# A change to a kernel

A Trainium2 kernel in raw Bass. Each change is traced through the code before it is run; then its result is given, and at the end why.

## The inputs

From the reference program:

~~~python
kernel_name = 'mk_vit_tower_d1_tok_img256_r4_a581df'
~~~

The reference program's inputs, by name, type and shape:

~~~text
x: float32 [16, 3, 224, 224]
L0_tok_W_embed: float32 [192, 64]
L0_tok_b_embed: float32 [64]
L0_tok_W_gcn: float32 [3, 64, 64]
L0_tok_b_gcn: float32 [3, 64]
L0_tok_W_out: float32 [64, 64]
L0_tok_b_out: float32 [64]
L0_tok_edge_index: int32 [2, 3024]
L0_attn_Win: float32 [64, 64]
L0_attn_bin_: float32 [64]
L0_attn_Wout: float32 [64, 64]
L0_attn_bout: float32 [64]
L0_attn_A: float32 [4, 64, 64]
L0_attn_Bm: float32 [4, 64, 64]
L0_attn_Cm: float32 [4, 64, 64]
L0_attn_Dm: float32 [4, 64, 64]
L0_ffn_attention_mask: float32 [8, 1, 1, 1024]
L0_ffn_wr: float32 [64, 1]
L0_ffn_br: float32 [1]
L0_ffn_w1: float32 [64, 256]
L0_ffn_b1: float32 [256]
L0_ffn_w2: float32 [256, 64]
L0_ffn_b2: float32 [64]
~~~

## The kernel

This version passes the check below. Parts that the changes do not touch are left out, as marked.

~~~python
from contextlib import ExitStack
import concourse.bass as bass
from concourse import mybir
F32 = mybir.dt.float32
BF16 = mybir.dt.bfloat16
I32 = mybir.dt.int32
ALU = mybir.AluOpType
ACT = mybir.ActivationFunctionType
AX = mybir.AxisListType
NB = 16
NP = NB // 2
HP = NP // 2
GRID = 28
N = GRID * GRID
TT = 112
NT = N // TT
HN = N // 2
CH = 64
LC = 28
NCH = N // LC
NG = 3
NL = 4
# ... lines 23 to 26 left out
QB = CH + 1
LEVELS = 5
KK = N // 2 - 1
UNITS = 2 * NT
# ... lines 31 to 40 stand in the diff
          c_ident, c_tri, c_sum, c_pos, c_digit, c_edges, c_band, c_deg, out):
    ctx = ExitStack()
    with ctx:
        def sb(name, shape, dt=F32):
            return ctx.enter_context(nc.sbuf_tensor(name, shape, dt))
        def sem(name):
            return ctx.enter_context(nc.semaphore(name))
        PS = ctx.enter_context(nc.psum_tensor("PS", [128, 8, 512], F32))
        TOK = NT * NB * CH
        UC = sb("UC", [128, NP, N])
        UCF = UC[:, :, :].rearrange("p g n -> p (g n)")
        BIG = sb("BIG", [128, 2 * TOK])
        T = BIG[0:TT, 0:TOK].rearrange("p (k b c) -> p k b c", k=NT, b=NB)
        RES = BIG[0:TT, TOK:].rearrange("p (k b c) -> p k b c", k=NT, b=NB)
        HW = BIG[0:TT, 0:TOK].rearrange("p (k g m) -> p k g m", k=NT, g=NP)
# ... lines 56 to 58 left out
        CM = sb("CM", [128, NT * N])
# ... lines 60 to 79 left out
        XTB = sb("XTB", [128, 2 * 3 * HN])
# ... lines 81 to 86 left out
        GEL = XTB[0:TT, 0:1024].rearrange("p (s c) -> p s c", s=2)
        R = sb("R", [128, NL, LC, QB])
        RF = R[:, :, :, :].rearrange("p l q c -> p (l q c)")
        W1 = RF[:, 0:512].rearrange("p (q m) -> p q m", q=4)
        W2 = RF[:, 512:1024].rearrange("p (q m) -> p q m", q=4)
        WR = RF[:, 1024:2048].rearrange("p (g d b) -> p g d b", g=NP, d=8)
# ... lines 93 to 101 left out
        SUMM = sb("SUMM", [128, 129])
# ... lines 103 to 107 left out
        WL = sb("WL", [128, 3, 128])
        BIAS = sb("BIAS", [128, 10])
        BROW = sb("BROW", [TT, 5, CH])
# ... lines 111 to 122 left out
        WROW = CM[:, 0:N]
# ... lines 124 to 127 left out
        CNT = sb("CNT", [128, 2])
        PREF = sb("PREF", [128, 2], I32)
        WTOK = sb("WTOK", [TT, NT, NB])
        GEB = sb("GEB", [TT, 2, NT, NB], BF16)
        GSUM = sb("GSUM", [TT, NB])
# ... lines 133 to 139 left out
        wr_set = sem("wr_set")
        zeroed = sem("zeroed")
# ... lines 142 to 172 left out
        tok_ev = sem("tok_ev")
        gel_used = sem("gel_used")
        t_ready = sem("t_ready")
        tp_mm = sem("tp_mm")
        uc_ready = sem("uc_ready")
        toep = sem("toep")
        taps_in = sem("taps_in")
# ... lines 180 to 187 left out
        mean_set = sem("mean_set")
        t_ready_p = sem("t_ready_p")
        res_b = sem("res_b")
        r_mm = sem("r_mm")
        cnt_rd = sem("cnt_rd")
        rad_mm = sem("rad_mm")
        msk_rd = sem("msk_rd")
        msk_mm = sem("msk_mm")
        f_mm = sem("f_mm")
# ... lines 197 to 202 stand in the diff
        prep, level_end = [], []
        def bank():
            return PS[:, 4 + len(prep) % 4, :]
        def product(mms, copies, after):
# ... lines 207 to 211 left out
        def layers(ap):
            return ap.rearrange("p (l c) -> p l c", l=NL)
        def blocks(dst, src):
            return [(dst(slice(64 * a, 64 * a + 64), a), src(slice(64 * a, 64 * a + 64))) for a in range(2)]
        def build_prep():
            b = bank()
            product([(b[0:64, l:l + 1], PAR[:, 2, l, 0:64], ONES[0:64, 128:129]) for l in range(NL)],
                    [(Q[l][:, 0, CH:QB], b[0:64, l:l + 1]) for l in range(NL)], -1)
            b = bank()
            product([(b[0:64, 64 * l:64 * l + 64], PAR[:, 0, l, 0:64], IDENT[0:64, 0:64]) for l in range(NL)],
# ... lines 222 to 280 left out
        def prep_level(i):
            lo = level_end[i - 1] if 0 < i <= len(level_end) else 0
# ... lines 283 to 287 left out
        halves = [slice(0, 64), slice(64, 128)]
# ... lines 289 to 294 left out
        par_loads += [(WIO[:, j, 64 * a:64 * a + 64], w) for j, w in enumerate((w_in, w_out)) for a in range(2)]
        wts_loads = [(POS[:, :], c_pos)]
        for s in halves:
            wts_loads += [
                (WE[s, :, s], w_embed.rearrange("(c q) m -> q c m", c=3)), (BIAS[s, 0:1], b_embed.unsqueeze(1)),
                (WG[s, :, s], w_gcn.rearrange("l c m -> c l m")), (BIAS[s, 1:4], b_gcn.rearrange("l c -> c l")),
                (WL[s, 0, s], w_tok), (BIAS[s, 4:8], b1.rearrange("(q c) -> c q", c=64)), (BIAS[s, 9:10], wr),
            ]
        late_loads = [
            (tri_f, c_tri), (SUMM[:, :], c_sum), (DIG[:, :], c_digit),
            (BROW[:, 0, :], b_tok.partition_broadcast(TT)), (BROW[:, 1, :], b_in.partition_broadcast(TT)),
            (BROW[:, 2, :], b_out.partition_broadcast(TT)), (BROW[:, 3, :], b2.partition_broadcast(TT)),
# ... lines 307 to 313 stand in the diff
                eng.wait_ge(t_ready_p, (2 * q + h) * (NT - DVE_N) + k - DVE_N + 1)
        ACT_E, DVE_E, POOL_E = [0, 2], [1], [3]
        def permuted(eng, e):
            n = e // 4
            if e % 4 in ACT_E:
                eng.wait_ge(perm_a, 2 * n + ACT_E.index(e % 4) + 1)
            elif e % 4 in DVE_E:
# ... lines 321 to 323 left out
        def permute(eng, copy, e, done):
# ... lines 325 to 329 left out
            copy(XP[:, e % 4, :, :].rearrange("p g (a j) -> p g a j", a=16),
                 src[:, GH * (e % 2):GH * (e % 2) + GH]).then_inc(done, 1)
        @block.sync
        def _(sp):
# ... lines 334 to 343 left out
            sp.wait_ge(zeroed, 1)
# ... lines 345 to 350 left out
            for l in range(NL):
                if l > 0:
                    sp.wait_ge(sconv_mm, 2 * l)
                else:
                    sp.wait_ge(zeroed, 3)
                    sp.wait_ge(pre_ev, NPREP)
                for a, s in enumerate(halves):
                    sp.dma_start(RW[s, :, 64 * a:64 * a + 64], R[s, l, :, 0:CH]).then_inc(taps_in, 16)
            sp.wait_ge(zeroed, 4)
# ... lines 360 to 362 left out
            for g in range(NP):
                sp.wait_ge(o_done, g + 1)
                for a in range(2):
                    sp.dma_start(out_v[:, :, 2 * g + a, :], T[:, :, 2 * g + a, :]).then_inc(stored, 16)
            sp.wait_ge(stored, 16 * NB)
        @block.tensor
        def _(pe):
            mm = nc.tensor.matmul
# ... lines 371 to 377 left out
            pe.wait_ge(zeroed, 2)
            pe.wait_ge(flag_mm, 1)
            mm(PS[0:1, 5, 0:1], ONES[0:EP, 0:1], NE_[:, 0:1], start=True, stop=True).then_inc(flag_mm, 1)
# ... lines 381 to 449 left out
            def hidden(l):
                for h in range(2):
                    if l > 0:
                        pe.wait_ge(h_ready, (l - 1) * NP + HP * (h + 1))
# ... lines 454 to 461 left out
            def aggregate(l, sparse):
                for g in range(NP):
                    n = l * NP + g
                    pe.wait_ge(hw_ev, l * UNITS + (g // HP + 1) * NT)
                    if n >= 2:
                        pe.wait_ge(agg_sc, n - 1)
                    for s in range(2):
                        started = False
                        for k in range(NT):
                            lo, hi = (max(TT * k - GRID, HN * s), min(TT * k + TT + GRID, HN * s + HN)) if sparse else \
# ... lines 472 to 474 left out
                            w = BAND[:, lo - TT * k + GRID:hi - TT * k + GRID] if sparse else ADJ[:, k, lo:hi]
                            last = mm(PS[:, 4 + 2 * (n % 2) + s, lo - HN * s:hi - HN * s], HW[:, k, g, :], w,
# ... lines 477 to 485 left out
            def tok_stage(s, w, h, ready):
                for k in range(NT):
                    n = s * UNITS + h * NT + k
                    ready(k)
                    if n >= 2:
                        pe.wait_ge(tok_ev, n - 1)
                    for g in range(HP):
                        last = mm(PS[0:TT, n % 2, 128 * g:128 * g + 128], UC[:, HP * h + g, TT * k:TT * k + TT],
                                  w, start=True, stop=True)
# ... lines 495 to 503 stand in the diff
                        pe.wait_ge(uc_ready, n - 1)
                    for g in range(HP):
                        last = nc.tensor.transpose(PS[:, 2 + n % 2, TT * g:TT * g + TT],
                                                   T[:, k, 8 * h + 2 * g:8 * h + 2 * g + 2, :], IDENT[0:TT, 0:TT])
# ... lines 508 to 523 stand in the diff
                    last = mm(PS[:, 6, 0:TT], RW[:, p, :], UCF[:, HP * N * h + LC - 1 - p:HP * N * (h + 1):LC],
                              start=(p == 0), stop=(p == LC - 1))
                    if p == LC - 1:
                        last.then_inc(sconv_mm, 1)
            def output_taps(s, p0, p1):
                l, h = s // 2, s % 2
                for p in range(p0, min(p1, LC)):
                    if p == 0:
                        pe.wait_ge(toep, l + 1)
                        if s > 1:
                            pe.wait_ge(zt_ev, s - 1)
                    last = mm(PS[0:64, 4 + h, 0:TT], RZ[:, p, 0:64], UCF[:, HP * N * h + LC - 1 - p:HP * N * (h + 1):LC],
# ... lines 536 to 538 left out
            def scan(s, r):
                sh = 1 << (r - 1)
                pe.wait_ge(scan_ev, (LEVELS + 1) * s + r)
                o = PS[:, 6 + r % 2, 0:TT].rearrange("p (g c) -> p g c", g=HP)
                mm(o, IDENT[:, :], SC[:, (r - 1) % 2, :, 1:LC + 1], start=True, stop=True)
                mm(o[:, :, sh:LC], SWS[:, s // 2, r - 1, :], SC[:, (r - 1) % 2, :, 1:LC + 1 - sh],
                   start=False, stop=True, skip_group_check=True).then_inc(scan_mm, 1)
            def z_states(s):
                pe.wait_ge(scan_ev, (LEVELS + 1) * (s + 1))
                mm(PS[0:64, 4 + s % 2, 0:TT], SWO[:, s // 2, :], SXF, start=False, stop=True,
                   skip_group_check=True).then_inc(z_mm, 1)
            def z_tokens(s):
                pe.wait_ge(z_ev, s + 1)
                zv = ZS[:, :, :].rearrange("p a (g k c) -> p c k g a", g=HP, c=4)
                for c in range(4):
                    last = mm(PS[0:TT, 4 + s % 2, 128:128 + 8 * NT], EJ[:, c, :], zv[:, c], start=(c == 0), stop=(c == 3))
                last.then_inc(zt_mm, 1)
            def advance(s):
                for r in range(1, LEVELS + 1):
# ... lines 558 to 568 stand in the diff
                pe.wait_ge(tok_ev, n - 1)
                for g in range(HP):
# ... lines 571 to 596 stand in the diff
                o = PS[0:TT, 7, 0:NT * NB].rearrange("p (k b) -> p k b", k=NT)
                mm(o, TRI[:, 0:TT], GEB[:, 1, :, :], start=True, stop=True)
                for k in range(NT - 1):
                    mm(o[:, k + 1:NT, :], TRI[:, TT:2 * TT],
                       GEB[:, 1, k:k + 1, :].broadcast_to([TT, NT - 1 - k, NB]), start=False, stop=True,
                       skip_group_check=True)
                mm(o, TRI[:, TT:2 * TT], GSB[:, :].unsqueeze(1).broadcast_to([TT, NT, NB]), start=False, stop=True,
                   skip_group_check=True).then_inc(msk_mm, 1)
            def up(g, q):
                for s in range(2):
                    n = 8 * g + 2 * q + s
# ... lines 608 to 614 stand in the diff
                n = 2 * g + s
# ... lines 616 to 656 stand in the diff
                if e + 2 < HALVES and (e + 2) % 4 in ACT_E:
                    permute(act, nc.scalar.copy, e + 2, perm_a)
                if e < 0:
# ... lines 660 to 662 left out
                for q in (0, 2):
                    act.wait_ge(emb_t, 3 * e + q + 1)
                    n = 5 if q < 2 else 4
                    nc.scalar.copy(XT[:, e % 2, :, 5 * q:5 * q + n, :],
                                   PS[:, q, 0:84 * n].rearrange("p (g c i) -> p c g i", g=n, c=3)).then_inc(emb_tv, 1)
            for l in range(NG):
                for g in range(NP):
                    n = l * NP + g
                    act.wait_ge(agg_sc, n + 1)
                    nc.scalar.activation(UC[:, g, :], AGG[:, n % 2, :], ACT.Relu,
# ... lines 673 to 686 stand in the diff
                else:
                    act.wait_ge(scan_mm, LEVELS * s + r)
                src = PS[:, 6 + r % 2, 0:TT].rearrange("p (g c) -> p g c", g=HP)
                if r < LEVELS:
                    nc.scalar.copy(SC[:, r % 2, :, 1:LC + 1], src).then_inc(scan_ev, 1)
                else:
                    nc.scalar.copy(SX[:, :, 1:LC], src[:, :, 0:LC - 1]).then_inc(scan_ev, 1)
            def z_out(s):
                act.wait_ge(z_mm, s + 1)
                for a in range(2):
                    rows = slice(32 * a, 32 * a + 32)
                    ins = nc.scalar.copy(ZS[rows, a, :], PS[rows, 4 + s % 2, 0:TT])
                ins.then_inc(z_ev, 1)
            def z_tokens(s):
                act.wait_ge(zt_mm, s + 1)
                if s > 1:
                    act.wait_ge(tok_ev, 2 * UNITS + (s - 1) * NT)
                nc.scalar.copy(ZT[:, s % 2, :, :].rearrange("p k b -> p (k b)"),
                               PS[0:TT, 4 + s % 2, 128:128 + 8 * NT]).then_inc(zt_ev, 1)
            def advance(s):
# ... lines 707 to 717 stand in the diff
                act.wait_ge(tok_mm, n + 1)
                if u >= 2:
                    act.wait_ge(gel_used, u - 1)
                for b in range(8):
                    ins = nc.scalar.activation(GEL[:, n % 2, CH * b:CH * b + CH], PS[0:TT, n % 2, CH * b:CH * b + CH],
                                               ACT.Gelu, bias=ZT[:, s % 2, k, b:b + 1])
# ... lines 724 to 737 stand in the diff
                for q in range(4):
                    for s in range(2):
                        n = 8 * g + 2 * q + s
# ... lines 741 to 750 stand in the diff
            def link(ins):
                chain[0] += 1
                ins.then_inc(pool_ch, 1)
                pool.wait_ge(pool_ch, chain[0])
            g_ = nc.gpsimd
            g_.memset(ONES[:, 0:128], 1.0)
            g_.memset(ONES[:, 128:129], 1.0 / CH)
            g_.memset(WE[:, :, :], 0.0)
            g_.memset(WG[:, :, :], 0.0)
            link(g_.memset(WL[:, :, :], 0.0))
            g_.memset(BIAS[:, :], 0.0).then_inc(zeroed, 1)
            pool.wait_ge(zeroed, 1)
# ... lines 763 to 765 left out
            g_.tensor_copy(II[:, 0:64], IDENT[0:64, 0:64])
            g_.tensor_copy(II[:, 64:128], IDENT[0:64, 0:64])
            for a in range(2):
                g_.tensor_scalar(CEN[:, 64 * a:64 * a + 64], IDENT[0:64, 0:64], -1.0 / CH, None, ALU.add)
# ... lines 770 to 782 left out
            g_.memset(TRI[:, TT:2 * TT], 1.0).then_inc(zeroed, 1)
            for e in range(HALVES):
                if e % 4 in POOL_E:
                    permute(pool, g_.tensor_copy, e, perm_p)
                if e == 3:
                    pool.wait_ge(perm_p, 1)
                    pool.wait_ge(late_in, 16 * len(late_loads))
                    link(g_.tensor_copy(TRI[:, 0:TT], tri_f))
# ... lines 791 to 794 left out
            with nc.gpsimd.If(other_graph > 0):
                g_.memset(EYEW[:, :], 0.0).then_inc(pool_gen, 1)
                pool.wait_ge(pool_gen, 1)
                g_.affine_select(out=EYEW[:, :], in_=EYEW[:, :], compare_op=ALU.not_equal, fill=1.0, base=N,
                                 pattern=[[-1, 2 * N]], channel_multiplier=1).then_inc(pool_gen, 1)
                pool.wait_ge(pool_gen, 2)
                g_.iota(IOTA[:, :], pattern=[[1, N]], base=0, channel_multiplier=0,
                        allow_small_or_imprecise_dtypes=True).then_inc(eye_set, 1)
                pool.wait_ge(eye_set, 1)
            pool.wait_ge(agg_mm, NG * NP)
            pool.wait_ge(h_ready, NG * NP)
            link(g_.memset(RZ[:, :, :], 0.0))
# ... lines 807 to 813 stand in the diff
                    link(g_.tensor_tensor(t, src[:, k, 8 * h:8 * h + 8, :], mean, ALU.subtract))
                    g_.tensor_tensor(t, t, rstd, ALU.mult).then_inc(t_ready_p, 1)
            for h in range(2):
                norm(0, h, RES)
                pool.wait_ge(t_ready, (h + 1) * DVE_N)
                rv = RES[:, :, 8 * h:8 * h + 8, :]
# ... lines 820 to 855 stand in the diff
            v_ = nc.vector
            def link(ins):
                chain[0] += 1
                ins.then_inc(dve_ch, 1)
                dve.wait_ge(dve_ch, chain[0])
            def rsqrt(v, y, t, link=link):
                link(v_.tensor_scalar(t.bitcast(I32), v.bitcast(I32), 1, None, ALU.logical_shift_right))
                link(v_.tensor_scalar(y.bitcast(I32), t.bitcast(I32), -1.0, float(0x5f3759df), ALU.mult, ALU.add))
                for _ in range(3):
                    link(v_.scalar_tensor_tensor(out=t, in0=y, scalar=-0.5, in1=y, op0=ALU.mult, op1=ALU.mult))
                    link(v_.tensor_tensor(t, t, v, ALU.mult))
                    link(v_.scalar_tensor_tensor(out=y, in0=t, scalar=1.5, in1=y, op0=ALU.add, op1=ALU.mult))
# ... lines 868 to 877 left out
            v_.tensor_reduce(NE_[:, 0:1], EC_GRID.bitcast(F32), AX.X, ALU.add).then_inc(flag_mm, 1)
# ... lines 879 to 888 left out
            def embedded(e):
                dve.wait_ge(emb_mm, e + 1)
                cols = slice(GH * (e % 2), GH * (e % 2) + GH)
                v_.scalar_tensor_tensor(out=UC[:, e // 2, :].rearrange("p (i g) -> p g i", i=GRID)[:, cols, :],
                                        in0=PS[:, 3, 0:HN].rearrange("p (g i) -> p g i", g=GH), scalar=BIAS[:, 0:1],
                                        in1=POS[:, :].rearrange("p (i g) -> p g i", i=GRID)[:, cols, :],
                                        op0=ALU.add, op1=ALU.add).then_inc(emb_ev, 1)
# ... lines 896 to 914 left out
            with nc.vector.If(other_graph > 0):
# ... lines 916 to 922 left out
                for s in range(2):
# ... lines 924 to 930 left out
                    for k in range(NT):
                        v_.tensor_copy(ADJ[:, k, HN * s:HN * s + HN], PS[0:TT, k, 0:HN]).then_inc(adj_ev, 1)
# ... lines 933 to 935 left out
            for l in range(NG):
                for h in range(2):
                    for k in range(NT):
                        n = l * UNITS + h * NT + k
                        dve.wait_ge(hw_mm, n + 1)
                        if h == 0 and k == 0 and l > 0:
                            dve.wait_ge(agg_mm, l * NP)
                        v_.tensor_scalar(HW[:, k, HP * h:HP * h + HP, :].rearrange("p g m -> p (g m)"), PS[0:TT, n % 2, :],
                                         DG[:, 1, k:k + 1], None, ALU.mult).then_inc(hw_ev, 1)
                for g in range(NP):
                    n = l * NP + g
# ... lines 947 to 950 left out
                    v_.tensor_tensor(AGG[:, n % 2, :].rearrange("p (s j) -> p s j", s=2), PS[:, b0:b0 + 2, 0:HN],
                                     DROW[:, :].rearrange("p (s j) -> p s j", s=2), ALU.mult).then_inc(agg_sc, 1)
            def norm(q, h, src, ready, twice=False):
# ... lines 954 to 960 stand in the diff
                me, mo = ST[:, h, :, 1], ST[:, h, :, 4]
                diff, var, tmp, eps_var = LNS[:, 0, :], LNS[:, 1, :], LNS[:, 2, :], LNS[:, 5, :]
                v_.tensor_tensor(diff, me, mo, ALU.subtract)
                v_.tensor_tensor(LNS[:, 3, :], me, mo, ALU.add)
                link(v_.tensor_tensor(tmp, ST[:, h, :, 2], ST[:, h, :, 5], ALU.add))
                v_.tensor_scalar(MEAN[:, h, :], LNS[:, 3, :], 0.5, None, ALU.mult)
                v_.tensor_tensor(LNS[:, 4, :], diff, diff, ALU.mult)
                link(v_.tensor_scalar(tmp, tmp, 1.0 / CH, None, ALU.mult))
                link(v_.scalar_tensor_tensor(out=var, in0=LNS[:, 4, :], scalar=0.25, in1=tmp, op0=ALU.mult, op1=ALU.add))
                link(v_.tensor_scalar(eps_var, var, EPS, None, ALU.add))
                rsqrt(eps_var, RSTD[:, h, :], tmp)
                if twice:
                    link(v_.tensor_tensor(tmp, RSTD[:, h, :], RSTD[:, h, :], ALU.mult))
                    link(v_.tensor_tensor(tmp, tmp, var, ALU.mult))
                    link(v_.tensor_scalar(eps_var, tmp, EPS, None, ALU.add))
                    rsqrt(eps_var, LNS[:, 3, :], tmp)
                    link(v_.tensor_tensor(RSTD[:, h, :], RSTD[:, h, :], LNS[:, 3, :], ALU.mult))
                v_.tensor_copy(LNS[:, 3, 0:1], LNS[:, 4, 0:1]).then_inc(mean_set, 1)
                mean, rstd = (v[:, h, 0:8 * DVE_N].rearrange("p (k b) -> p k b", b=8).unsqueeze(3)
                              .broadcast_to([TT, DVE_N, 8, CH]) for v in (MEAN, RSTD))
                t = T[:, 0:DVE_N, 8 * h:8 * h + 8, :]
                link(v_.tensor_tensor(t, src[:, 0:DVE_N, 8 * h:8 * h + 8, :], mean, ALU.subtract))
                for k in range(DVE_N):
                    v_.tensor_tensor(t[:, k], t[:, k], rstd[:, k], ALU.mult).then_inc(t_ready, 1)
            def row(j):
                return BROW[:, j, :].unsqueeze(1).broadcast_to([TT, 8, CH])
            def from_psum(s, h, dst, other):
                for k in range(NT):
                    n = s * UNITS + h * NT + k
                    dve.wait_ge(tok_mm, n + 1)
                    v_.tensor_tensor(dst[:, k, 8 * h:8 * h + 8, :], PS[0:TT, n % 2, :].rearrange("p (b c) -> p b c", b=8),
                                     other(k), ALU.add).then_inc(tok_ev, 1)
# ... lines 993 to 1002 stand in the diff
                    diag = bass.AP(tensor=flat.tensor, offset=flat.offset + LC + 32 * a,
                                   ap=[list(flat.ap[0]), [ZW - 1, LC], [1, LC]])
# ... lines 1005 to 1021 stand in the diff
                link(v_.tensor_tensor(KEY[:, 3:4], KEY[:, 2:3], key, ALU.bitwise_xor))
            def radix(r):
                sh = RADIX[r]
                tail = r == len(RADIX) - 1
                link(v_.tensor_tensor(KEY[:, 0:1], PREF[:, 0:1], DIG[:, r:r + 1], ALU.bitwise_or))
                threshold(KEY[:, 0:1])
                link(v_.tensor_scalar(JUNK, WROW, KEY[:, 3:4].bitcast(F32), 0.0, ALU.is_ge, ALU.add, accum_out=CNT[:, 0:1]))
                v_.tensor_scalar(CNT[:, 1:2], CNT[:, 0:1], SUMM[:, 128:129], 0.5 if tail else 1.0, ALU.is_ge,
# ... lines 1030 to 1036 stand in the diff
            def mask_rows():
                threshold(PREF[:, 0:1])
                thr = KEY[0:NB, 3:4].bitcast(F32)
                v_.tensor_scalar(GTR, WROW[0:NB, :], thr, None, ALU.is_gt)
# ... lines 1041 to 1049 stand in the diff
                o = PS[0:TT, 7, 0:NT * NB].rearrange("p (k b) -> p k b", k=NT)
# ... lines 1051 to 1093 stand in the diff
def _shape_constants():
    import numpy as np
    pos = np.arange(N, dtype=np.float32)[:, None]
    div = np.exp(np.arange(0, CH, 2, dtype=np.float32) * np.float32(-np.log(10000.0) / CH)).astype(np.float32)
    ang = (pos * div).astype(np.float32).astype(np.float64)
    pe = np.zeros((N, CH), np.float32)
# ... lines 1100 to 1102 left out
    same = np.equal(np.arange(128)[:, None] % NB, np.arange(128)[None, :] % NB).astype(np.float32)
    d = (np.arange(128) // NB).astype(np.int64)[:, None]
    digit = np.concatenate([(d << s if s else d & 3) for s in RADIX], 1)
    reach = np.where(d == 0, 0, KK).astype(np.float32)
    digit[:NB] = 0x00800000
    digit = (digit & 0xFFFFFFFF).astype(np.uint32).view(np.int32)
# ... lines 1109 to 1146 left out
~~~

## The check

Each version is built for the chip and then run in the instruction-level simulator with its race detector on. The run must end, and the outputs must be finite and agree with the reference within bounds. A version can fail by a data race, a semaphore race, a deadlock, NaN or inf, wrong values, a read of memory that it has not written, or a refusal by the build. The simulator fills memory that was never written with NaN and refuses most reads of bytes that still belong to an earlier tile.

## Change 1, to the kernel above

~~~diff
--- before.py
+++ after.py
@@ -31,10 +31,13 @@
 EPS = 1e-5
 RADIX = [29, 26, 23, 20, 17, 14, 11, 8, 5, 2, 0]
 BW = TT + 2 * GRID
-YB0 = 2
+YB0 = 4
 HALVES = 2 * NP
 GH = GRID // 2
+MASK_BANK = [2, 3, 6]
+FIRST = 3
 STEPS = 2 * NL
+ORDER = {(4, 1): (5, 0), (5, 0): (4, 1)}
 DVE_N = 5
 def tower(nc, x, w_embed, b_embed, w_gcn, b_gcn, w_tok, b_tok, edges, w_in, b_in, w_out, b_out,
           A, B, C, D, wr, br, w1, b1, w2, b2,
@@ -197,6 +200,9 @@
         f_ev = sem("f_ev")
         y_mm = sem("y_mm")
         y_ev = sem("y_ev")
+        y_b = sem("y_b")
+        w_mm = sem("w_mm")
+        w_ev = sem("w_ev")
         o_done = sem("o_done")
         stored = sem("stored")
         block = ctx.enter_context(nc.Block())
@@ -307,7 +313,10 @@
             (BROW[:, 4, :], b2.partition_broadcast(TT)),
             (BIAS[:, 8:9], br.partition_broadcast(128)),
         ]
+        def turned(r, h):
+            return (2 * h + r) * NT if r < 2 else r * UNITS + h * NT
         def normed(eng, q, h, k):
+            q, h = ORDER.get((q, h), (q, h))
             if k < DVE_N:
                 eng.wait_ge(t_ready, (2 * q + h) * DVE_N + k + 1)
             else:
@@ -495,9 +504,9 @@
                     last.then_inc(tok_mm, 1)
             def transposes(r, h, k0=0, k1=NT):
                 for k in range(k0, k1):
-                    n = r * UNITS + h * NT + k
+                    n = turned(r, h) + k
                     if r == 1:
-                        pe.wait_ge(tok_ev, n + 1)
+                        pe.wait_ge(tok_ev, UNITS + h * NT + k + 1)
                     else:
                         normed(pe, max(r - 1, 0), h, k)
                     if n >= 2:
@@ -508,16 +517,16 @@
                     last.then_inc(tp_mm, 1)
             for h in range(2):
                 tok_stage(0, WL[:, 0, :], h, lambda k: pe.wait_ge(h_ready, (NG - 1) * NP + HP * (h + 1)))
-            for h in range(2):
+            def mixer_input(h):
                 transposes(0, h)
-                tok_stage(1, WL[:, 1, :], h, lambda k: pe.wait_ge(uc_ready, h * NT + k + 1))
-            for h in range(2):
+                tok_stage(1, WL[:, 1, :], h, lambda k: pe.wait_ge(uc_ready, turned(0, h) + k + 1))
                 transposes(1, h)
+            mixer_input(0)
             def state_taps(s, p0, p1):
                 l, h = s // 2, s % 2
                 for p in range(p0, min(p1, LC)):
                     if p == 0:
-                        pe.wait_ge(uc_ready, (l + 1) * UNITS + (h + 1) * NT)
+                        pe.wait_ge(uc_ready, turned(l + 1, h) + NT)
                         pe.wait_ge(taps_in, 32 * (l + 1))
                         if s > 0:
                             pe.wait_ge(scan_ev, (LEVELS + 1) * s)
@@ -558,11 +567,7 @@
                     output_taps(s, 6 * r - 6, 6 * r)
                     scan(s, r)
                 z_states(s)
-                if s > 0:
-                    transposes((s - 1) // 2 + 2, (s - 1) % 2, 0, 2)
                 z_tokens(s)
-                if s > 0:
-                    transposes((s - 1) // 2 + 2, (s - 1) % 2, 2, NT)
             def direct(s, k):
                 l, h = s // 2, s % 2
                 n = 2 * UNITS + s * NT + k
@@ -571,26 +576,41 @@
                     last = mm(PS[0:TT, n % 2, 128 * g:128 * g + 128], UC[:, HP * h + g, TT * k:TT * k + TT],
                               SWD[:, l, :, :], start=True, stop=True)
                 last.then_inc(tok_mm, 1)
+            def project(h, k):
+                w = h * NT + k
+                pe.wait_ge(uc_ready, turned(5, h) + k + 1)
+                if w >= 2:
+                    pe.wait_ge(w_ev, w - 1)
+                for g in range(HP):
+                    last = mm(PS[0:TT, 6 + w % 2, 128 * g:128 * g + 128], UC[:, HP * h + g, TT * k:TT * k + TT],
+                              WL[:, 2, :], start=True, stop=True)
+                last.then_inc(w_mm, 1)
             state_taps(0, 0, LC)
             advance(0)
+            mixer_input(1)
             for s in range(STEPS):
+                last_step = s + 1 == STEPS
                 for k in range(NT):
                     direct(s, k)
-                    if s + 1 < STEPS:
-                        state_taps(s + 1, 4 * k, 4 * k + 4)
-                if s + 1 < STEPS:
+                    if s > 0 and k < 3:
+                        transposes((s - 1) // 2 + 2, (s - 1) % 2, (0, 2, 5)[k], (2, 5, NT)[k])
+                    if not last_step:
+                        lo, hi = (4 * k, 4 * k + 4) if s == 0 else (7 * (k - 3), 7 * (k - 2))
+                        state_taps(s + 1, max(lo, 0), max(hi, 0))
+                    elif k >= 3:
+                        project(0, 2 * (k - 3))
+                        if 2 * (k - 3) + 1 < NT:
+                            project(0, 2 * (k - 3) + 1)
+                if not last_step:
                     advance(s + 1)
-            tok_stage(6, WL[:, 2, :], 0, lambda k: pe.wait_ge(uc_ready, 5 * UNITS + k + 1))
-            transposes(5, 1)
-            tok_stage(6, WL[:, 2, :], 1, lambda k: pe.wait_ge(uc_ready, 5 * UNITS + NT + k + 1))
             def radix(r):
                 pe.wait_ge(cnt_rd, r + 1)
-                mm(PS[:, 6, 0:1], SUMM[:, 0:128], CNT[:, 1:2], start=True, stop=True).then_inc(rad_mm, 1)
+                mm(PS[:, 7, 0:1], SUMM[:, 0:128], CNT[:, 1:2], start=True, stop=True).then_inc(rad_mm, 1)
             def masks():
                 pe.wait_ge(msk_rd, 1)
                 for v, row in enumerate((WROW[0:NB, :], GTR, EQR)):
                     for k in range(NT):
-                        last = nc.tensor.transpose(PS[0:TT, 4 + v, NB * k:NB * k + NB], row[:, TT * k:TT * k + TT],
+                        last = nc.tensor.transpose(PS[0:TT, MASK_BANK[v], NB * k:NB * k + NB], row[:, TT * k:TT * k + TT],
                                                    IDENT[0:NB, 0:NB])
                 last.then_inc(msk_mm, 1)
                 pe.wait_ge(msk_rd, 2)
@@ -608,7 +628,7 @@
                     if n >= 2:
                         pe.wait_ge(f_ev, n - 1)
                     else:
-                        pe.wait_ge(tok_ev, 7 * UNITS)
+                        pe.wait_ge(tok_ev, 6 * UNITS)
                     mm(PS[:, n % 2, 0:HN], W1[:, q, :], UC[:, g, HN * s:HN * s + HN],
                        start=True, stop=True).then_inc(f_mm, 1)
             def down(g, s):
@@ -616,41 +636,44 @@
                 pe.wait_ge(f_ev, 8 * g + 8)
                 if n >= 2:
                     pe.wait_ge(y_ev, n - 1)
-                if n < 2:
-                    pe.wait_ge(uc_ready, 7 * UNITS - NT)
                 for k in range(4 * s, min(4 * s + 4, NT)):
                     for q in range(4):
                         last = mm(PS[0:TT, YB0 + s, 128 * (k - 4 * s):128 * (k - 4 * s) + 128],
                                   HID[:, g % 2, q, TT * k:TT * k + TT], W2[:, q, :], start=(q == 0), stop=(q == 3))
                 last.then_inc(y_mm, 1)
+            def pair(g, part):
+                if part < 2:
+                    up(g, 2 * part)
+                    up(g, 2 * part + 1)
+                else:
+                    down(g, part - 2)
             transposes(6, 0)
             pe.wait_ge(mlp_in, 16 * 4)
-            pe.wait_ge(uc_ready, 6 * UNITS + NT)
-            for q in range(4):
-                up(0, q)
+            pe.wait_ge(uc_ready, turned(6, 0) + NT)
+            for g in range(FIRST):
+                for part in range(4):
+                    pair(g, part)
+                if g == 0:
+                    transposes(5, 1)
+                    for k in range(NT):
+                        project(1, k)
             transposes(6, 1)
             pe.wait_ge(uc_ready, 7 * UNITS)
             pe.wait_ge(wr_set, 1)
             for s in range(2):
                 for g in range(NP):
-                    last = mm(PS[:, 4 + s, 0:HN], WR[:, g, :, :].rearrange("p d b -> p (d b)"), UC[:, g, HN * s:HN * s + HN],
+                    last = mm(PS[:, 6 + s, 0:HN], WR[:, g, :, :].rearrange("p d b -> p (d b)"), UC[:, g, HN * s:HN * s + HN],
                               start=(g == 0), stop=(g == NP - 1))
             last.then_inc(r_mm, 1)
             r = 0
-            for g in range(NP):
+            for g in range(FIRST, NP):
                 for part in range(4):
-                    if part < 2:
-                        if g > 0:
-                            up(g, 2 * part)
-                            up(g, 2 * part + 1)
-                    else:
-                        down(g, part - 2)
+                    pair(g, part)
                     if r < len(RADIX):
                         radix(r)
-                        r += 1
                     elif r == len(RADIX):
                         masks()
-                        r += 1
+                    r += 1
         @block.scalar
         def _(act):
             for e in range(-2, HALVES):
@@ -673,14 +696,13 @@
                                          bias=BIAS[:, 1 + l:2 + l]).then_inc(h_ready, 1)
             def to_uc(r, h, k0=0, k1=NT):
                 for k in range(k0, k1):
-                    n = r * UNITS + h * NT + k
+                    n = turned(r, h) + k
                     act.wait_ge(tp_mm, n + 1)
                     nc.scalar.copy(UC[:, HP * h:HP * h + HP, TT * k:TT * k + TT],
                                    PS[:, 2 + n % 2, 0:HP * TT].rearrange("p (g t) -> p g t", g=HP))\
                         .then_inc(uc_ready, 1)
-            for r in range(2):
-                for h in range(2):
-                    to_uc(r, h)
+            to_uc(0, 0)
+            to_uc(1, 0)
             def scan(s, r):
                 if r == 0:
                     act.wait_ge(sconv_mm, s + 1)
@@ -707,11 +729,7 @@
                 for r in range(LEVELS + 1):
                     scan(s, r)
                 z_out(s)
-                if s > 0:
-                    to_uc((s - 1) // 2 + 2, (s - 1) % 2, 0, 2)
                 z_tokens(s)
-                if s > 0:
-                    to_uc((s - 1) // 2 + 2, (s - 1) % 2, 2, NT)
             def gelu(s, k):
                 n = 2 * UNITS + s * NT + k
                 u = s * NT + k
@@ -724,14 +742,16 @@
                 ins.then_inc(tok_ev, 1)
             act.wait_ge(zeroed, 2)
             advance(0)
+            to_uc(0, 1)
+            to_uc(1, 1)
             for s in range(STEPS):
                 act.wait_ge(zt_ev, s + 1)
                 for k in range(NT):
                     gelu(s, k)
+                    if s > 0 and k < 3:
+                        to_uc((s - 1) // 2 + 2, (s - 1) % 2, (0, 2, 5)[k], (2, 5, NT)[k])
                 if s + 1 < STEPS:
                     advance(s + 1)
-            to_uc(5, 1)
-            to_uc(6, 0)
             def mlp_gelu(g):
                 if g >= 2:
                     act.wait_ge(y_mm, 2 * g - 2)
@@ -741,10 +761,22 @@
                         act.wait_ge(f_mm, n + 1)
                         nc.scalar.activation(HID[:, g % 2, q, HN * s:HN * s + HN], PS[:, n % 2, 0:HN],
                                              ACT.Gelu_apprx_tanh, bias=BIAS[:, 4 + q:5 + q]).then_inc(f_ev, 1)
-            mlp_gelu(0)
-            to_uc(6, 1)
-            for g in range(1, NP):
+            def y_out(g, s):
+                nk, k0 = (4 if s == 0 else 3), 4 * s
+                act.wait_ge(y_mm, 2 * g + s + 1)
+                if s == 0:
+                    act.wait_ge(res_b, 3 + g // HP)
+                nc.scalar.copy(T[:, k0:k0 + nk, 2 * g:2 * g + 2, :].rearrange("p k a c -> p k (a c)"),
+                               PS[0:TT, YB0 + s, 0:128 * nk].rearrange("p (k m) -> p k m", k=nk)).then_inc(y_ev, 1)
+            to_uc(6, 0)
+            for g in range(NP):
+                if g == FIRST:
+                    to_uc(6, 1)
                 mlp_gelu(g)
+                y_out(g, 0)
+                y_out(g, 1)
+                if g == 0:
+                    to_uc(5, 1)
         @block.gpsimd
         def _(pool):
             chain = [0]
@@ -807,7 +839,8 @@
             g_.memset(RW[:, :, :], 0.0).then_inc(zeroed, 1)
             pool.wait_ge(zeroed, 3)
             def norm(q, h, src):
-                pool.wait_ge(mean_set, 2 * q + h + 1)
+                place = ORDER.get((q, h), (q, h))
+                pool.wait_ge(mean_set, 2 * place[0] + place[1] + 1)
                 for k in range(DVE_N, NT):
                     t = T[:, k, 8 * h:8 * h + 8, :]
                     mean, rstd = (v[:, h, 8 * k:8 * k + 8].unsqueeze(2).broadcast_to([TT, 8, CH]) for v in (MEAN, RSTD))
@@ -820,36 +853,49 @@
                 for k in range(NT):
                     ins = g_.tensor_tensor(rv[:, k], rv[:, k], BROW[:, 2, :].unsqueeze(1).broadcast_to([TT, 8, CH]), ALU.add)
                 ins.then_inc(res_b, 1)
-            for l in range(NL):
-                for h in range(2):
-                    for k in range(NT):
-                        u = l * UNITS + h * NT + k
-                        pool.wait_ge(tok_ev, 2 * UNITS + u + 1)
-                        tv = T[:, k, 8 * h:8 * h + 8, :]
-                        g_.tensor_tensor(tv, tv, GEL[:, u % 2, :].rearrange("p (b c) -> p b c", b=8),
-                                         ALU.add).then_inc(gel_used, 1)
-                    norm(1 + l, h, T)
-                if l + 1 == NL:
-                    pool.wait_ge(taps_in, 32 * NL)
-                    pool.wait_ge(toep, NL)
-                    link(g_.memset(RF[:, 0:2048], 0.0))
-                    for a, s in enumerate(halves):
-                        flat = RF[s, 1024:2048]
-                        diag = bass.AP(tensor=flat.tensor, offset=flat.offset + a,
-                                       ap=[list(flat.ap[0]), [8 * NB + 2, NP], [NB, 8]])
-                        link(g_.tensor_copy(diag, BIAS[s, 9:10].unsqueeze(2).broadcast_to([64, NP, 8])))
-                    g_.memset(GSUM[:, :], 0.0).then_inc(zeroed, 1)
-                    pool.wait_ge(zeroed, 4)
-                    g_.memset(GSUM[:, :], 0.0).then_inc(wr_set, 1)
-                    pool.wait_ge(wr_set, 1)
-            for h in range(2):
+            def mlp_room():
+                pool.wait_ge(taps_in, 32 * NL)
+                pool.wait_ge(toep, NL)
+                link(g_.memset(RF[:, 0:1024], 0.0))
+                g_.memset(RF[:, 1024:2048], 0.0).then_inc(zeroed, 1)
+                pool.wait_ge(zeroed, 4)
+                for a, s in enumerate(halves):
+                    flat = RF[s, 1024:2048]
+                    diag = bass.AP(tensor=flat.tensor, offset=flat.offset + a,
+                                   ap=[list(flat.ap[0]), [8 * NB + 2, NP], [NB, 8]])
+                    link(g_.tensor_copy(diag, BIAS[s, 9:10].unsqueeze(2).broadcast_to([64, NP, 8])))
+                g_.memset(GSUM[:, :], 0.0).then_inc(wr_set, 1)
+                pool.wait_ge(wr_set, 1)
+            def last_norm(h):
                 norm(5, h, RES)
-                pool.wait_ge(t_ready, (10 + h + 1) * DVE_N)
-                pool.wait_ge(t_ready_p, (10 + h + 1) * (NT - DVE_N))
+                for k in (DVE_N - 1, NT - 1):
+                    normed(pool, 5, h, k)
                 for k in range(NT):
                     rv = RES[:, k, 8 * h:8 * h + 8, :]
                     ins = g_.tensor_tensor(rv, rv, T[:, k, 8 * h:8 * h + 8, :], ALU.add)
                 ins.then_inc(res_b, 1)
+            def b2_added(g):
+                pool.wait_ge(y_ev, 2 * g + 2)
+                t = T[:, :, 2 * g:2 * g + 2, :].rearrange("p k a c -> p k (a c)")
+                row = BROW[:, 3:5, :].rearrange("p a c -> p (a c)").unsqueeze(1).broadcast_to([TT, NT, 2 * CH])
+                g_.tensor_tensor(t, t, row, ALU.add).then_inc(y_b, 1)
+            for s in range(STEPS):
+                l, h = s // 2, s % 2
+                if s == STEPS - 2:
+                    mlp_room()
+                for k in range(NT):
+                    u = s * NT + k
+                    pool.wait_ge(tok_ev, 2 * UNITS + u + 1)
+                    tv = T[:, k, 8 * h:8 * h + 8, :]
+                    g_.tensor_tensor(tv, tv, GEL[:, u % 2, :].rearrange("p (b c) -> p b c", b=8),
+                                     ALU.add).then_inc(gel_used, 1)
+                if s == STEPS - 1:
+                    last_norm(0)
+                norm(1 + l, h, T)
+            b2_added(0)
+            last_norm(1)
+            for g in range(1, NP):
+                b2_added(g)
         @block.vector
         def _(dve):
             chain = [0]
@@ -954,7 +1000,7 @@
                 for k in range(NT):
                     ready(k)
                     if k == 0 and q > 0:
-                        dve.wait_ge(t_ready_p, (2 * q + h - 1) * (NT - DVE_N))
+                        normed(dve, q - 1, h, NT - 1)
                     for b in range(8):
                         ins = v_.bn_stats(ST[:, h, 8 * k + b, :], src[:, k, 8 * h + b, :])
                 link(ins)
@@ -993,10 +1039,6 @@
             dve.wait_ge(late_in, 16 * len(late_loads))
             from_psum(0, 0, RES, lambda k: row(0))
             from_psum(0, 1, RES, lambda k: row(0))
-            norm(0, 0, RES, lambda k: dve.wait_ge(tok_ev, k + 1))
-            from_psum(1, 0, T, lambda k: row(1))
-            norm(0, 1, RES, lambda k: dve.wait_ge(tok_ev, NT + k + 1))
-            from_psum(1, 1, T, lambda k: row(1))
             def toeplitz(l):
                 for a, s in enumerate(halves):
                     flat = RZ[s, :, :].rearrange("p q z -> p (q z)")
@@ -1005,17 +1047,28 @@
                     link(v_.tensor_copy(diag, R[s, l, :, CH].unsqueeze(1).broadcast_to([64, LC, LC])))
                 v_.memset(RZ[halves[1], :, 60:64], 0.0)
                 v_.memset(RZ[halves[0], :, LC:60], 0.0).then_inc(toep, 1)
+            norm(0, 0, RES, lambda k: dve.wait_ge(tok_ev, k + 1))
+            from_psum(1, 0, T, lambda k: row(1))
             dve.wait_ge(zeroed, 3)
             toeplitz(0)
+            norm(0, 1, RES, lambda k: dve.wait_ge(tok_ev, NT + k + 1))
+            from_psum(1, 1, T, lambda k: row(1))
+            def last_norm(h):
+                dve.wait_ge(res_b, h + 1)
+                for k in range(NT):
+                    w = h * NT + k
+                    dve.wait_ge(w_mm, w + 1)
+                    rv = RES[:, k, 8 * h:8 * h + 8, :]
+                    v_.tensor_tensor(rv, PS[0:TT, 6 + w % 2, :].rearrange("p (b c) -> p b c", b=8), rv, ALU.add).then_inc(w_ev, 1)
+                norm(5, h, RES, lambda k: dve.wait_ge(w_ev, h * NT + k + 1))
             for s in range(STEPS):
+                if s == STEPS - 1:
+                    last_norm(0)
                 if s % 2 and s + 1 < STEPS:
                     dve.wait_ge(zconv_mm, s + 1)
                     toeplitz(s // 2 + 1)
                 norm(1 + s // 2, s % 2, T, lambda k: dve.wait_ge(gel_used, s * NT + k + 1), s // 2 + 1 == NL)
-            for h in range(2):
-                dve.wait_ge(res_b, h + 1)
-                from_psum(6, h, RES, lambda k: RES[:, k, 8 * h:8 * h + 8, :])
-                norm(5, h, RES, lambda k: dve.wait_ge(tok_ev, 6 * UNITS + h * NT + k + 1))
+            last_norm(1)
             def threshold(key):
                 link(v_.tensor_scalar(KEY[:, 1:2], key, 31, -1, ALU.arith_shift_right, ALU.bitwise_xor))
                 link(v_.tensor_scalar(KEY[:, 2:3], KEY[:, 1:2], -2147483648, None, ALU.bitwise_or))
@@ -1030,7 +1083,7 @@
                                  ALU.mult).then_inc(cnt_rd, 1)
             def digit(r):
                 dve.wait_ge(rad_mm, r + 1)
-                link(v_.tensor_scalar(PREF[:, 1:2], PS[:, 6, 0:1], -1.0, None, ALU.add))
+                link(v_.tensor_scalar(PREF[:, 1:2], PS[:, 7, 0:1], -1.0, None, ALU.add))
                 if RADIX[r]:
                     link(v_.tensor_scalar(PREF[:, 1:2], PREF[:, 1:2], RADIX[r], None, ALU.logical_shift_left))
                 link(v_.tensor_tensor(PREF[:, 0:1], PREF[:, 0:1], PREF[:, 1:2], ALU.bitwise_or))
@@ -1041,9 +1094,9 @@
                 v_.tensor_scalar(EQR, WROW[0:NB, :], thr, None, ALU.is_equal).then_inc(msk_rd, 1)
             def masks():
                 dve.wait_ge(msk_mm, 1)
-                v_.tensor_copy(WTOK[:, :, :].rearrange("p k b -> p (k b)"), PS[0:TT, 4, 0:TT])
-                v_.tensor_copy(GEB[:, 0, :, :].rearrange("p k b -> p (k b)"), PS[0:TT, 5, 0:TT])
-                link(v_.tensor_copy(GEB[:, 1, :, :].rearrange("p k b -> p (k b)"), PS[0:TT, 6, 0:TT]))
+                v_.tensor_copy(WTOK[:, :, :].rearrange("p k b -> p (k b)"), PS[0:TT, MASK_BANK[0], 0:TT])
+                v_.tensor_copy(GEB[:, 0, :, :].rearrange("p k b -> p (k b)"), PS[0:TT, MASK_BANK[1], 0:TT])
+                link(v_.tensor_copy(GEB[:, 1, :, :].rearrange("p k b -> p (k b)"), PS[0:TT, MASK_BANK[2], 0:TT]))
                 link(v_.tensor_reduce(GSUM[:, :], GEB[:, 0, :, :].rearrange("p k b -> p b k"), AX.X, ALU.add))
                 v_.tensor_copy(GSB[:, :], GSUM[:, :]).then_inc(msk_rd, 1)
                 dve.wait_ge(msk_mm, 2)
@@ -1051,43 +1104,21 @@
                 link(v_.scalar_tensor_tensor(out=few, in0=o, scalar=float(KK), in1=GEB[:, 1, :, :], op0=ALU.is_lt, op1=ALU.mult))
                 link(v_.tensor_tensor(few, few, GEB[:, 0, :, :], ALU.add))
                 link(v_.tensor_tensor(WM[:, :, :], few, WTOK[:, :, :], ALU.mult))
-            def b2_row(nk):
-                return BROW[:, 3:5, :].rearrange("p a c -> p (a c)").unsqueeze(1).broadcast_to([TT, nk, 2 * CH])
-            def y_out(g, s):
-                nk, k0 = (4 if s == 0 else 3), 4 * s
-                dve.wait_ge(y_mm, 2 * g + s + 1)
-                if s == 0:
-                    dve.wait_ge(res_b, 3 + g // HP)
-                v_.tensor_tensor(T[:, k0:k0 + nk, 2 * g:2 * g + 2, :].rearrange("p k a c -> p k (a c)"),
-                                 PS[0:TT, YB0 + s, 0:128 * nk].rearrange("p (k m) -> p k m", k=nk), b2_row(nk), ALU.add)\
-                    .then_inc(y_ev, 1)
             def finish(g):
-                dve.wait_ge(y_ev, 2 * g + 2)
+                dve.wait_ge(y_b, g + 1)
                 t = T[:, :, 2 * g:2 * g + 2, :]
                 link(v_.tensor_tensor(t, t, WM[:, :, 2 * g:2 * g + 2].unsqueeze(3).broadcast_to([TT, NT, 2, CH]), ALU.mult))
                 v_.tensor_tensor(t, t, RES[:, :, 2 * g:2 * g + 2, :], ALU.add).then_inc(o_done, 1)
             dve.wait_ge(r_mm, 1)
-            link(v_.tensor_scalar(WROW.rearrange("p (s j) -> p s j", s=2), PS[:, 4:6, 0:HN], BIAS[:, 8:9], None, ALU.add))
+            link(v_.tensor_scalar(WROW.rearrange("p (s j) -> p s j", s=2), PS[:, 6:8, 0:HN], BIAS[:, 8:9], None, ALU.add))
             link(v_.memset(PREF[:, :], 0))
-            r = 0
-            masked = 0
+            for r in range(len(RADIX)):
+                radix(r)
+                digit(r)
+            mask_rows()
+            masks()
             for g in range(NP):
-                for part in range(4):
-                    if r < len(RADIX):
-                        radix(r)
-                    elif r == len(RADIX):
-                        mask_rows()
-                    if part >= 2:
-                        y_out(g, part - 2)
-                    if r < len(RADIX):
-                        digit(r)
-                    elif r == len(RADIX):
-                        masks()
-                    r += 1
-                if r > len(RADIX):
-                    while masked <= g:
-                        finish(masked)
-                        masked += 1
+                finish(g)
 _INS = ["x", "L0_tok_W_embed", "L0_tok_b_embed", "L0_tok_W_gcn", "L0_tok_b_gcn", "L0_tok_W_out", "L0_tok_b_out",
         "L0_tok_edge_index", "L0_attn_Win", "L0_attn_bin_", "L0_attn_Wout", "L0_attn_bout", "L0_attn_A", "L0_attn_Bm",
         "L0_attn_Cm", "L0_attn_Dm", "L0_ffn_wr", "L0_ffn_br", "L0_ffn_w1", "L0_ffn_b1", "L0_ffn_w2", "L0_ffn_b2"]
~~~

### Trace

1. The hunks, in order.
 - `YB0` goes 2 to 4. New `MASK_BANK`, `FIRST=3`, `ORDER`.
 - New semaphores `y_b`, `w_mm`, `w_ev`.
 - New `turned(r,h)`; `normed` remaps (q,h) through `ORDER`.
 - PE transposes take `n` from `turned`. The mixer input is split per half, and `state_taps` waits on a `turned` value.
 - PE `advance` loses its transposes, which move into the direct loop; `project` uses banks 6 and 7.
 - The radix product moves to bank 7. `down` loses a `uc_ready` wait, and the MLP loop is reordered around `transposes(6,0)`, `(5,1)` and `(6,1)`.
 - ACT: `to_uc` calls follow, and `y_out` moves here from DVE.
 - Pool: `mlp_room`, `last_norm`, `b2_added`, and remapped `mean_set` waits.
 - DVE: reordered norms, `last_norm`, the radix loop after the norms, and `finish` waiting on `y_b`.

2. Constants: NT=7, UNITS=14, NP=8, HP=4, STEPS=8, DVE_N=5. `turned`: (0,0)=0, (1,0)=7, (0,1)=14, (1,1)=21, (2,0)=28, (4,1)=63, (5,0)=70, (5,1)=77, (6,0)=84, (6,1)=91.

3. Mixer input. PE runs `mixer_input(0)`: transposes (0,0) with n=0..6, then (1,0) with n=7..13. ACT runs `to_uc(0,0)`, `to_uc(1,0)`, the same n. `state_taps(0)` waits `uc_ready` >= turned(1,0)+7 = 14, which is met. Does `advance(0)` starve because `output_taps` needs `toep` 1? DVE runs `norm(0,0)`, `from_psum(1,0)`, `toeplitz(0)`, needing only tok_stage 1 half 0, which PE has already issued. It closes. After `advance(0)`, PE runs (0,1) n=14..20 and (1,1) n=21..27, while ACT runs `to_uc(0,1)`, `to_uc(1,1)`. `direct(0,0)` has n=28 and waits `tok_ev` >= 27; from_psum gives 28.

4. The step loop. s=1: k=0,1,2 transpose (2,0) in parts 0-2, 2-5, 5-7, n=28..34; ACT copies them after gelu k=0,1,2 with the same ranges. `state_taps(2, ...)` gets `max(7*(k-3),0)`: empty for k<3, then 0-7, 7-14, 14-21, 21-28. Its wait is turned(2,0)+7 = 35, reached after k=2. s=4 gives (3,1), n=49..55. s=7 gives (5,0), n=70..76. The total of transposes issued by the end of s=7 is 28 + 7*7 = 77, and `uc_ready` can reach 77.

5. Could `to_uc` overwrite UC columns still being read? For s=1, half 0 is rewritten while `direct(1,k)` reads half 1. Half 0's last readers were issued before the transposes, and MATMULs complete in program order per the Trainium skill's PSUM page, so `tp_mm` on the transpose covers them.

6. The last step, s=7. `project(0,0)` at k=3 waits turned(5,0)+1 = 71, met. `project(0,2)` at k=4 waits `w_ev` >= 1. DVE reaches `last_norm(0)` before `norm(4,1)`; it needs `res_b` >= 1 (Pool, early) and `w_mm` >= 1. Each w alternates banks 6/7 behind `w_ev`. Scan traffic on those banks ended with `advance(7)`, whose chain the PE already waited through. No stall here.

7. Norm order. DVE does (4,0), then (5,0), then (4,1), then (5,1). `ORDER` places (5,0) at (4,1), so Pool waits `mean_set` >= 10, then 11 for (4,1). DVE's increments are the 10th and 11th. `normed(dve, 4, 0, 6)` asks `t_ready_p` >= 8*2+2 = 18; Pool has done nine norms of 2 each, 18. Is T half 0 rewritten under `transposes(5,0)`? DVE's `w_mm` 7 requires `project(0,6)`, hence `uc_ready` 77, so it is ordered.

8. `mlp_room` at s=6 waits `taps_in` 128 and `toep` 4. `toeplitz(3)` runs on DVE at s=5, and the taps for l=3 need `sconv_mm` 6, reached in the s=4 loop. It closes.

9. After the loop PE issues, in this order: `transposes(6,0)`, then the g loop, in which g=0 has `transposes(5,1)`, then `transposes(6,1)`. Does `turned` number them in that order? Its code for r >= 2 is `r * UNITS + h * NT`, with no lookup in `ORDER`. So `transposes(6,0)` starts at n = 84 although only 77 transposes precede it.

10. Run k=0. r=6, so `normed(pe, 5, 0, 0)` maps to (4,1): `t_ready` >= 9*5+1 = 46, supplied by DVE's tenth norm. Then `if n >= 2:` followed by `pe.wait_ge(uc_ready, n - 1)`, that is `uc_ready` >= 83. ACT increments `uc_ready` once per `to_uc` trip. Its trips so far are 77, and its next call is `to_uc(6, 0)`, whose first line `act.wait_ge(tp_mm, n + 1)` asks `tp_mm` >= 85. `tp_mm` is at 77 and only PE transposes raise it.

11. Can some other increment fill the gap? The missing seven would come from (5,1), n=77..83. PE issues `transposes(5, 1)` only inside `if g == 0:`, after `pair(0, ...)` and behind the stuck wait. ACT issues `to_uc(5, 1)` after `mlp_gelu(0)` and both `y_out`, behind its own stuck wait. The old code had `to_uc(5,1)` before `to_uc(6,0)` on ACT and `transposes(5,1)` first on PE, so the formula matched there. The lines left out belong to other stages, and every printed `uc_ready` increment is in `to_uc`.

12. The other engines: DVE's `last_norm(1)` waits `w_mm` >= 8, from `project(1,0)` behind PE's wait. Pool's `b2_added(0)` waits `y_ev` >= 2, from ACT's `y_out`. SP waits `o_done`. Nobody advances.

13. Remaining places, briefly. `y_out` on ACT copies PSUM banks 4 and 5 into SBUF, which the Trainium skill's PSUM table allows to ScalarE. Pool's `b2_added` touches only SBUF. The radix and mask changes are reached only after the stop. No earlier fault shows in the printed lines.

14. Forecast: the PE wait for `uc_ready` 83 against 77, crossed with ACT's wait for `tp_mm` 85 against 77, is certain on every schedule. The run should stop at the first transpose of (6,0).

Verdict before the run: it deadlocks (chance of passing: 3 in 100).

### Result

The version deadlocked.

~~~text
DeadlockException: Deadlock detected!
simulate(): machine quiescent with 37 timeline(s) still parked — deadlock:
  core 0 I-130: parked on SemWait { wait: SyncWait { sync_type: semaphore, id: 169, ant_name: Some("o_done"), wait_mode: sem_ge_imm, wait_value: Some(1), wait_reg: None }, receive_overhead_ns: 0 }
  core 0 I-3342: parked on SemWait { wait: SyncWait { sync_type: semaphore, id: 143, ant_name: Some("uc_ready"), wait_mode: sem_ge_imm, wait_value: Some(83), wait_reg: None }, receive_overhead_ns: 29 }
  core 0 I-4977: parked on SemWait { wait: SyncWait { sync_type: semaphore, id: 142, ant_name: Some("tp_mm"), wait_mode: sem_ge_imm, wait_value: Some(85), wait_reg: None }, receive_overhead_ns: 8 }
[cut]
~~~

## Trying a fix

Steps 9 to 11 already found this fault. The parked `uc_ready` 83 is PE's wait at n = 84 for (6,0); `tp_mm` 85 is ACT's matching `to_uc(6, 0)`. Both counts are 77. `turned` must swap (5,1) and (6,0), as `ORDER` does for the norms.

~~~diff
--- before.py
+++ after.py
@@ -315,5 +315,8 @@
         ]
         def turned(r, h):
-            return (2 * h + r) * NT if r < 2 else r * UNITS + h * NT
+            if r < 2:
+                return (2 * h + r) * NT
+            q, h = ORDER.get((r - 1, h), (r - 1, h))
+            return (q + 1) * UNITS + h * NT
         def normed(eng, q, h, k):
             q, h = ORDER.get((q, h), (q, h))
~~~

Now (6,0) takes n = 77 to 83, (5,1) 84 to 90 and (6,1) 91 to 97, the issue order on PE and ACT. `project(1, k)` waits for 85 to 91, the MLP for 84, and the final 98 is met. Bank parity stays shared. The tail, with `y_out`, `b2_added` and the mask banks, has not yet run; its printed waits close, but where `HID` lies is left out. That leaves a modest risk. Chance of passing: 86 in 100.

The patched version passed the check.

The pass confirms that the counts now follow the issue order, and that the MLP, radix and mask lines after the stop run clean in the simulator; the patched version was not run on a chip. The patch cures the fault: it adds no wait and gives up nothing of the change. `to_uc`, `project` and `state_taps` all take their counts from `turned`, so no second place needs mending.

## Why change 1 failed

The rule comes from the code: a wait must ask for no more than the increments that can come without passing that wait, and its count must be reached only after the event it stands for. A count derived from a stage's place holds to this as long as the stages are issued in the order that the formula assumes. Before the change, PE and ACT both took (5, 1) before (6, 0), so `r * UNITS + h * NT` agreed with that order and protected these waits. A chip would hang too (not run): the Trainium skill's page on debugging hangs names an unsatisfiable set of semaphore waits as a cause.

The trace in hindsight. The forecast was right, by the real cause. Steps 9 and 10 decided it, and step 11 closed the escape that (5, 1) might supply the missing seven.

One side claim is false. Step 3 says that `toeplitz(0)` is reached "needing only tok_stage 1 half 0". The printed line `dve.wait_ge(zeroed, 3)` stands before it, so it also needs Pool's third `zeroed` increment. The conclusion of that step survives, since the run got far past it.

The failing run settles that the mixer input, the step loop and `project(0, k)` do not stall. The pass of the patched version settles the later MLP and radix order in the simulator. Step 11 set aside left-out lines but rested on the printed increments.

To carry over. When a change swaps the order in which two stages are issued, evaluate every helper that turns a stage into a semaphore count in the new order, and compare its value with the increments that can come without passing the wait; here `normed` was remapped through `ORDER` and `turned` was not.
